# Two-layer transformer forward pass, ternary feed-forward weights, two sequences per core

A Trainium2 kernel in raw Bass for eight cores, and a series of changes to it. Each change is traced through the code, then its result is given.

The Python code fills one Queue per engine; put turns the tokens in after into semaphore waits, drops those the queue has already waited for, and returns a new token if the instruction signals. Block A normalises and projects the input and runs causal attention, block B runs the ternary feed-forward part, and blocks C and D do the second layer, ending in y_out. Generators on k.side and k.bg are stepped by k.tick, so that their instructions are queued between those of the main loops. One SBUF arena, addressed in KB, is shared by all blocks, and PSUM is handled as eight banks whose free lists carry the last reader's token. Small statistics live in six rotating slots of k.scr, drawn by emit_stats.

## The inputs

The reference program's inputs, by name, type and shape, before any split over the cores:

~~~text
L0_attn_x: float32 [16, 2048, 1024]
L0_attn_wq: float32 [1024, 256]
L0_attn_bq: float32 [256]
L0_attn_wqc: float32 [256, 896]
L0_attn_bqc: float32 [896]
L0_attn_wqr: float32 [1024, 128]
L0_attn_bqr: float32 [128]
L0_attn_wkv: float32 [1024, 256]
L0_attn_bkv: float32 [256]
L0_attn_wkr: float32 [1024, 128]
L0_attn_bkr: float32 [128]
L0_attn_wkc: float32 [256, 896]
L0_attn_bkc: float32 [896]
L0_attn_wv: float32 [256, 1024]
L0_attn_bv: float32 [1024]
L0_attn_wo: float32 [1024, 1024]
L0_attn_bo: float32 [1024]
L0_ffn_W_fc: float32 [4096, 1024]
L0_ffn_ln_w: float32 [4096]
L0_ffn_ln_b: float32 [4096]
L0_ffn_W_proj: float32 [1024, 4096]
L1_attn_w_qkv: float32 [1024, 3072]
L1_attn_w_out: float32 [1024, 1024]
L1_attn_b_out: float32 [1024]
L1_attn_mask_logits: float32 [33]
L1_ffn_q_node_w: float32 [15, 1024]
L1_ffn_q_node_b: float32 [15]
L1_ffn_q_w1: float32 [16, 1024, 64]
L1_ffn_q_b1: float32 [16, 64]
L1_ffn_q_w2: float32 [16, 64, 1024]
L1_ffn_q_b2: float32 [16, 1024]
L1_ffn_k_node_w: float32 [15, 1024]
L1_ffn_k_node_b: float32 [15]
L1_ffn_k_w1: float32 [16, 1024, 64]
L1_ffn_k_b1: float32 [16, 64]
L1_ffn_k_w2: float32 [16, 64, 1024]
L1_ffn_k_b2: float32 [16, 1024]
L1_ffn_v_node_w: float32 [15, 1024]
L1_ffn_v_node_b: float32 [15]
L1_ffn_v_w1: float32 [16, 1024, 64]
L1_ffn_v_b1: float32 [16, 64]
L1_ffn_v_w2: float32 [16, 64, 1024]
L1_ffn_v_b2: float32 [16, 1024]
~~~

## The kernel

This version passes the check below. Parts that the changes do not touch are left out, as marked.

~~~python
import math
import numpy as np
from contextlib import ExitStack
import concourse.bass as bass
import concourse.mybir as mybir
from concourse.bass_utils import run_bass_kernel_spmd
F32 = mybir.dt.float32
BF16 = mybir.dt.bfloat16
AF = mybir.ActivationFunctionType
ALU = mybir.AluOpType
AX = mybir.AxisListType
P = 128
S = 2048
D = 1024
NT = 16
NQB = 4
NSEQ = 2
NCORE = 8
EPS = 1e-5
BIG = float(2.0 ** 100)
NSCR = 6
SUM_US, TERN_US, CAST_US = 1.4, 3.0, 7.0
MXC = 112
XT_KB, K_KB, V_KB, Q_KB, WO_KB = 0, 32, 64, 97, 129
STG_KB, PT_KB, QZ_KB, POST_KB = 145, 153, 159, 179
TRI_KB, E16_KB, ONEROW_KB, MX_KB = 191, 191.25, 191.53125, 191.78125
EC_KB, SUM_KB, REC_KB, ROW_KB, G_KB, NW_KB = 192, 194, 196, 197, 199, 203
ONES_KB = 205.5
ARENA_KB = 206
class Queue:
    def __init__(self, sem, attach):
        self.sem = sem
        self.attach = attach
        self.count = 0
        self.items = []
        self.seen = {}
    def put(self, fn, after=(), signal=True, landing=None):
        most = {}
        for sem, val in flat(after):
            if val > most.get(sem.name, (sem, 0))[1]:
                most[sem.name] = (sem, val)
        waits = []
        for name, tok in most.items():
            if self.seen.get(name, 0) < tok[1]:
                self.seen[name] = tok[1]
                waits.append(tok)
        if landing is not None:
            self.items.append((fn, waits, (landing.sem, 16)))
            landing.count += 16
            return (landing.sem, landing.count)
        if signal:
            self.count += 1
            self.items.append((fn, waits, (self.sem, 1)))
            return (self.sem, self.count)
        self.items.append((fn, waits, None))
        return None
    def run(self, e):
        for fn, waits, inc in self.items:
            last = None
            if waits and self.attach and fn is not None:
                last = waits[-1]
                waits = waits[:-1]
            for sem, val in waits:
# ... lines 64 to 67 left out
            if last is not None:
                ins.wait_op(last[0], last[1], "sem-ge")
            if inc is not None:
                ins.then_inc(inc[0], inc[1])
def flat(toks):
    if toks is None:
        return
    if isinstance(toks, tuple) and len(toks) == 2 and isinstance(toks[1], int):
        yield toks
        return
    for t in toks:
        yield from flat(t)
class Landing:
    def __init__(self, sem):
        self.sem = sem
        self.count = 0
class Bank:
    def __init__(self, idx):
        self.idx = idx
        self.free = []
        self.ready = 0.0
class Side:
    def __init__(self):
        self.gens = []
    def add(self, gen):
        self.gens.append(gen)
    def step(self, n=1):
        for _ in range(n):
            for _ in range(len(self.gens)):
# ... lines 97 to 101 left out
                self.gens.append(g)
                if waits is not True:
                    break
class Ctx:
    def __init__(self, nc, stack):
        self.nc = nc
        self.stack = stack
        sem = lambda n: stack.enter_context(nc.semaphore(n))
# ... lines 110 to 115 left out
        self.arena = stack.enter_context(
            nc.sbuf_tensor("arena", [P, int(ARENA_KB * 512)], BF16))
        self.cols = stack.enter_context(nc.sbuf_tensor("cols", [P, 448], F32))
        self.ncol = 0
        self.names = {}
        self.pall = stack.enter_context(nc.psum_tensor("pall", [P, 4096], F32))
# ... lines 122 to 127 left out
    def landing(self):
        self.nland += 1
        return Landing(self.stack.enter_context(self.nc.semaphore(f"dma{self.nland}")))
    def bf(self, kb, n, p0=0, p1=P):
        o = int(round(kb * 512))
        return self.arena[p0:p1, o:o + n]
    def f32(self, kb, n, p0=0, p1=P):
        o = int(round(kb * 512))
        return self.arena[p0:p1, o:o + 2 * n].bitcast(F32)
    def col(self, n):
        o = self.ncol
        self.ncol += n
        assert self.ncol <= 448
        return self.cols[:, o:o + n]
    def named(self, name, n):
        if name not in self.names:
            self.names[name] = self.col(n)
        return self.names[name]
    def ps(self, b, n=1):
        return self.pall[:, b * 512:(b + n) * 512]
    def psbf(self, b):
        return self.pall[:, b * 512:(b + 1) * 512].bitcast(BF16)
    def mm(self, out, lhsT, rhs, start, stop, after=(), signal=False):
        return self.pe.put(lambda e: e.matmul(out, lhsT, rhs, start=start, stop=stop),
                           after, signal)
    def tr(self, out, in_, ident, after=(), signal=False):
        def f(e):
            with self.nc.allow_low_precision(reason="bf16 transpose"):
                return e.transpose(out, in_, ident)
        return self.pe.put(f, after, signal)
    def activ(self, out, in_, func, bias=0.0, scale=1.0, after=()):
        return self.act.put(
            lambda e: e.activation(out, in_, func, bias=bias, scale=scale), after)
    def tt(self, q, out, a, b, op, after=()):
        return q.put(lambda e: e.tensor_tensor(out, a, b, op), after)
    def ts(self, q, out, a, s1, s2, op0, op1=None, after=(), accum=None):
        if op1 is None:
            return q.put(lambda e: e.tensor_scalar(out, a, s1, None, op0,
                                                   accum_out=accum), after)
        return q.put(lambda e: e.tensor_scalar(out, a, s1, s2, op0, op1,
                                               accum_out=accum), after)
    def stt(self, q, out, a, s, b, op0, op1, after=()):
        return q.put(lambda e: e.scalar_tensor_tensor(out, a, s, b, op0, op1), after)
    def copy(self, q, out, in_, after=()):
        return q.put(lambda e: e.tensor_copy(out, in_), after)
    def red(self, out, in_, op, after=(), absval=None):
        return self.dve.put(
            lambda e: e.tensor_reduce(out, in_, AX.X, op, apply_absolute_value=absval),
            after)
    def memset(self, q, ap, v, after=()):
        return q.put(lambda e: e.memset(ap, v), after)
    def dmat(self, out, in_, landing, after=()):
        return self.sp.put(lambda e: e.dma_start_transpose(out, in_), after,
                           landing=landing)
    def dma(self, out, in_, landing, after=(), q=None):
        return (q or self.sp).put(lambda e: e.dma_start(out=out, in_=in_), after,
                                  landing=landing)
    def tick(self, dt, ns=1, nb=0):
        self.now += dt
        self.side.step(ns)
        self.bg.step(nb)
    def idle(self):
        self.tick(0.3, 1, 0 if self.side.gens else 1)
    def drain(self):
        while self.side.gens:
            self.idle()
    def pause(self, us):
        until = self.now + us
        while self.now < until:
            yield True
    def main(self, gen):
        while True:
            try:
                next(gen)
            except StopIteration as end:
                return end.value
            self.idle()
# ... lines 205 to 218 left out
    def give(self, banks, tok, lag):
        for b in banks:
            b.free = [tok]
            b.ready = self.now + lag
            self.xpool.append(b)
def v3(ap, a, b):
    return ap.rearrange("p (a b) -> p a b", a=a)
def dims(ap, shape):
    return bass.AP(ap.tensor, ap.offset, [list(ap.ap[0])] + shape)
def host_prep(inp):
    C = lambda x: np.ascontiguousarray(x, dtype=np.float32)
# ... lines 230 to 274 left out
def host_consts():
    C = lambda x: np.ascontiguousarray(x, dtype=np.float32)
    c = {}
    c["c_ident"] = np.eye(P, dtype=np.float32)
    DR = 128
# ... lines 280 to 327 left out
INPUTS = {
# ... lines 329 to 345 left out
CAST = ["l1f_v_w1", "l1f_v_w2", "l1f_k_w1", "l1f_k_w2",
        "l1f_q_w1", "l1f_q_w2"]
def declare(nc, k):
    d = {}
    for n, shape in INPUTS.items():
        d[n] = nc.dram_tensor(n, list(shape), F32, kind="ExternalInput").ap()
    inner = lambda n, shape, dt: nc.dram_tensor(n, shape, dt, kind="Internal").ap()
# ... lines 353 to 360 left out
    d["y_out"] = nc.dram_tensor("y_out", [NSEQ, S, D], F32, kind="ExternalOutput").ap()
# ... lines 362 to 409 left out
def emit_biases(k):
    d = k.d
    k.t_const = [k.dma(ap, d[n], k.landing()) for n, ap in k.bias.items()]
def emit_late_consts(k):
    d = k.d
    k.t_const.append(k.dma(k.nb, d["l1f_nb"], k.landing()))
    k.t_i16 = k.dma(k.i16[0:16, :], d["c_ident"][0:16, 0:16], k.landing())
    k.t_ec = k.dma(k.ec, d["c_ec"], k.landing(), q=k.gp)
    k.t_tri = [k.dma(k.tri, d["c_tri"], k.landing(), q=k.gp),
               k.dma(k.e16, d["c_e16"], k.landing(), q=k.gp)]
    k.t_mx = k.dma(k.mx, d["c_mx"], k.landing(), q=k.gp)
def land(k, name):
    if name not in k.l:
        k.l[name] = k.landing()
    return k.l[name]
def tile_rows(t):
    return slice(t * P, (t + 1) * P)
def load_resid(k, src, t, after):
    i = k.ntile % 2
    k.ntile += 1
    while k.xrbusy[i]:
        yield True
    k.xrbusy[i] = True
    tok = k.dma(k.xr[i], src[tile_rows(t), :], k.xrl[i], [after, k.xrfree[i]])
    return i, tok
def emit_stats(k, halves, after, scale=None):
    s = k.scr[k.nscr % NSCR]
    k.nscr += 1
    a = k.dve.put(lambda e: e.bn_stats(s["st"][:, 0:6], halves[0]), [after, s["free"]])
    s["free"] = []
    b = k.dve.put(lambda e: e.bn_stats(s["st"][:, 6:12], halves[1]), ())
    c = k.dve.put(lambda e: e.bn_aggr(s["ag"], s["st"]), [a, b])
    if scale is None:
        e_ = k.ts(k.dve, s["ve"], s["ag"][:, 1:2], EPS, None, ALU.add, after=c)
    else:
        f = k.ts(k.dve, s["ve"], s["ag"][:, 1:2], scale, scale, ALU.mult, ALU.mult,
                 after=c)
        e_ = k.ts(k.dve, s["ve"], s["ve"], EPS, None, ALU.add, after=f)
    r = k.tt(k.gp, s["rs"], s["ve"], k.epsneg, ALU.pow, after=[e_, k.t_ones])
    return s, c, r
def emit_norm_tile(k, src, src_tok, t, xt_free, xout, lo=None):
    s, c, r = emit_stats(k, (src[:, 0:512], src[:, 512:1024]), src_tok)
    yield from k.pause(3.0)
# ... lines 453 to 466 left out
    return done
def emit_post(k, ps, ps_tok, banks_give, t, xi, x_tok, seq, xt_free, xout, lo=None):
    s, c, r = emit_stats(k, (ps[:, 0:512], ps[:, 512:1024]), ps_tok)
    yield from k.pause(3.0)
# ... lines 471 to 481 left out
def emit_vones(k, after):
    v = dims(k.V[:, 64:65], [[130, 128], [1, 2]])
    return k.memset(k.gp, v, 1.0, after)
def emit_attention(k, tag, causal, bias_of, bias_tok, q_tok, k_tok, v_tok, finish, rate,
# ... lines 486 to 491 left out
    for qb in range(NQB):
        for c in range(8):
            nk = 4 * qb + 4 if causal else 16
            for kt in range(nk):
                off = max(0, kt - 4 * qb) * 128 if causal else 0
                steps.append((qb, c, kt, off, kt == nk - 1))
    sbank = [(k.bank[0], k.bank[1]), (k.bank[2], k.bank[3])]
    k.ob = [k.bank[4], k.bank[5]]
    pt_free = k.zone.setdefault("pt", [[], [], []])
    stg_free = k.zone.setdefault("stg", [[], []])
    sum_toks = []
    state = {"npair": 0, "sum_toks": [], "evac": [], "late": None}
    k.zone.setdefault("sum", [])
    k.zone.setdefault("rec", [])
    k.zone["rec_used"] = False
    p_tok = {}
    def emit_s(i):
        qb, c, kt, off, last = steps[i]
        s = sbank[i % 2]
        n = 512 - off
        for h in range(2):
            lhs = k.K[64 * h:64 * h + 64, c, kt * 128:(kt + 1) * 128]
            rhs = k.Q[64 * h:64 * h + 64, c, qb * 512 + off:(qb + 1) * 512]
            out = k.ps(s[h].idx)[:, off:512]
            tok = k.mm(out, lhs, rhs, True, True,
                       [s[h].free, q_tok(qb), k_tok] if True else (), h == 1)
        k.last_qk = tok
        j = i % 3
        src = v3(k.ps(s[0].idx, 2), 2, 512)[:, :, off:512]
        dst = pt[j][:, :, off:512]
        e = k.activ(dst, src, AF.Exp, bias=bias_of(qb, c), scale=0.125,
                    after=[tok, bias_tok(qb), pt_free[j]])
        s[0].free = [e]
        s[1].free = [e]
        p_tok[i] = e
        if qb == 0:
            emit_mask(i)
    def emit_mask(i):
        qb, c, kt, off, last = steps[i]
        if causal and kt >= 4 * qb:
            dd = pt[i % 3][:, :, off:off + 128]
            tri = dims(k.tri, [[0, 2], [1, 128]])
            p_tok[i] = k.tt(k.dve, dd, dd, tri, ALU.mult, [p_tok[i], k.t_tri])
    def emit_pv(i):
        qb, c, kt, off, last = steps[i]
        j = i % 3
        vb = kt * 1040 + c * 130
        for h in range(2):
            ob = k.ob[h]
            tok = k.mm(k.ps(ob.idx)[:, off:512],
                       k.V[:, vb + 2 * h:vb + 2 * h + 128], pt[j][:, h, off:512],
                       kt == 0, last,
                       [p_tok[i], v_tok] + ([ob.free] if kt == 0 else []), h == 1)
        pt_free[j] = [tok]
        if not last:
            return
        par = state["npair"] % 2
        state["npair"] += 1
        if act_copy:
            w0 = k.activ(stg[par][:, 0:512], k.ps(k.ob[0].idx), AF.Identity,
                         after=[tok, stg_free[par]])
        else:
            w0 = k.copy(k.dve, stg[par][:, 0:512], k.ps(k.ob[0].idx), [tok, stg_free[par]])
        w1 = k.copy(k.dve, stg[par][:, 512:1024], k.ps(k.ob[1].idx), [tok, stg_free[par]])
        k.ob[0].free = [w0]
        k.ob[1].free = [w1]
        swap_banks()
        qs = slice(qb * 512, (qb + 1) * 512)
        a = k.copy(k.gp, k.Q[0:64, c, qs], stg[par][0:64, 0:512], [w0])
        b = k.copy(k.dve, k.Q[64:128, c, qs], stg[par][64:128, 512:1024], [w1])
        s0 = k.dma(sums[2 * c:2 * c + 1, :], stg[par][64:65, 0:512], sl[par][0],
                   [w0, k.zone["sum"]])
        s1 = k.dma(sums[2 * c + 1:2 * c + 2, :], stg[par][63:64, 512:1024], sl[par][1],
                   [w1])
        stg_free[par] = [a, b, s0, s1]
        state["sum_toks"] += [s0, s1]
        state["evac"] += [a, b]
        if c == 7:
            state["late"] = [3, qb, state["sum_toks"], state["evac"], 0]
            state["sum_toks"] = []
            state["evac"] = []
    def swap_banks():
        ready = [b for b in k.xpool if b.ready <= k.now]
        if len(ready) < 2 or k.want:
            return
        for b in k.ob:
            b.ready = k.now + 2.0
        k.xpool, k.ob = k.ob, ready
    def emit_recip():
        n, qb, toks, evac, part = state["late"]
        if n > 0:
            state["late"][0] -= 1
            return
        if part == 0:
            while k.zone["rec_used"]:
                k.idle()
            k.zone["rec_used"] = True
        cols = slice(part * 128, (part + 1) * 128)
        def frec(e):
            with k.nc.allow_low_precision(reason="recip"):
                return e.reciprocal(k.rec[0:16, cols], sums[:, cols])
        r = k.dve.put(frec, [toks, k.zone["rec"]])
        if part < 3:
            state["late"][4] += 1
            return
        state["late"] = None
        k.zone["sum"] = [r]
        k.side.add(finish(qb, r, evac))
    for i in range(len(steps)):
        emit_s(i)
        if i >= 1 and steps[i - 1][0]:
            emit_mask(i - 1)
        if i >= 2:
            emit_pv(i - 2)
        if state["late"]:
            emit_recip()
        rs, rb = rate(steps[i][0], i, causal and steps[i][2] >= 4 * steps[i][0])
        k.tick(0.55 + 0.55 * (512 - steps[i][3]) / 512, rs, rb)
    emit_mask(len(steps) - 1)
    emit_pv(len(steps) - 2)
    emit_pv(len(steps) - 1)
    while state["late"]:
        emit_recip()
    k.zone["vfree"] = [pt_free[j][0] for j in range(3)]
def emit_finish_qb(k, qb, r, evac, w_tok, load_src, load_after, seq, xt_free, xout,
                   lo=None, after_tiles=None):
    qs = slice(qb * 512, (qb + 1) * 512)
    oks = []
    yield from k.pause(7.0 if qb == NQB - 1 else 2.0)
# ... lines 621 to 666 left out
A_KB = [dict(wq=32, wkv=36, wqr=40, wkr=44, cos=145, sin=149, wqc=153, wv=175),
        dict(wq=165, wkv=169, wqr=145, wkr=149, cos=153, sin=157, wqc=161, wv=175)]
def a_state(k, wstart):
    k.astate = {"w": {}, "xin": [None] * NT, "wstart": wstart}
def emit_a_weights(k, seq):
    d = k.d
    st = k.astate
    def wload(name, kb, kc, n, after=()):
        v = v3(k.bf(kb, kc * n), kc, n)
        tok = k.dma(v, d[name].rearrange("(c p) m -> p c m", p=P), land(k, name),
                    [st["wstart"], after], q=k.gp)
        st["w"][name] = (v, tok)
# ... lines 679 to 700 left out
def emit_a_start(k, seq, start):
    d = k.d
    st = k.astate
    st["start"] = start
    x = d["x_in"][seq]
    for t in range(NT):
        k.t_cneg = k.memset(k.dve, k.cnegs[seq][t], 0.0)
    xs = [k.f32(97 + 4 * i, 1024) for i in range(4)]
    xb = [k.bf(kb, 1024) for kb in ((G_KB, G_KB + 2, POST_KB + 8, POST_KB + 10) if seq else
                                    (52, 54, 56, 58))]
    xl = [land(k, f"pre{i}") for i in range(4)]
    bl = [land(k, f"preb{i}") for i in range(4)]
    nmr = k.named("a_nmr", 4)
    xfree = [[st["wstart"]] for _ in range(4)]
    bfree = [[st["wstart"]] for _ in range(4)]
    x_tok = {}
    def load(t):
        i = t % 4
        x_tok[t] = k.dma(xs[i], x[tile_rows(t), :], xl[i], xfree[i])
    for t in range(4):
        load(t)
    live = []
    def tile(t):
        i = t % 4
        src = xs[i]
        s, c, r = emit_stats(k, (src[:, 0:512], src[:, 512:1024]), x_tok[t])
        yield from k.pause(2.5)
        n = k.stt(k.dve, nmr[:, i:i + 1], s["ag"][:, 0:1], -1.0, s["rs"], ALU.mult,
                  ALU.mult, [c, r])
        a = k.activ(xb[i], src, AF.Identity, bias=nmr[:, i:i + 1], scale=s["rs"],
                    after=[n, bfree[i]])
        xfree[i] = [a]
        s["free"] = [a]
        if t + 4 < NT:
            load(t + 4)
        yield
        while not start and seq:
            yield True
        if seq == 0:
            yield from k.pause(1.5)
            b = k.bank[6 + t % 2]
            for dc in range(8):
                ds = slice(dc * 128, (dc + 1) * 128)
                tok = k.tr(k.psbf(b.idx)[:, ds], xb[i][:, ds], k.identb,
                           [a, k.t_identb, b.free] if dc == 0 else (), dc == 7)
            w = k.activ(k.XT[:, :, tile_rows(t)], v3(k.psbf(b.idx), 8, 128), AF.Identity,
                        after=[tok])
            b.free = [w]
            bfree[i] = [tok]
        else:
            w = k.dmat(k.XT[:, :, tile_rows(t)], xb[i], bl[i], [a, start])
            bfree[i] = [w]
        st["xin"][t] = w
        live.remove(t)
    for t in range(NT):
        while len(live) > 2:
            yield True
        live.append(t)
        k.side.add(tile(t))
        yield
def emit_block_a(k, seq, xout):
# ... lines 762 to 877 left out
    nmax = [k.named("a_q2", 4)[0:16, :],
            k.named("a_k2", 4)[0:16, :]]
    def norm_mms(c, dst, tok, first, last):
        i = state["nsq"] % 2
        state["nsq"] += 1
        sq = k.tt(k.dve, sqb[i], dst[:, c, :], dst[:, c, :], ALU.mult, [tok, sqfree[i]])
        def later():
            for nq in range(4):
                t_ = k.mm(k.ps(nq), k.e16[:, 14 - 2 * c:142 - 2 * c],
                          sqb[i][:, nq * 512:(nq + 1) * 512], first, last,
                          [sq, k.bank[nq].free, k.t_tri], nq == 3)
            sqfree[i] = [t_]
            return t_
# ... lines 891 to 953 left out
    def finish(qb, r, evac):
        while seq == 0 and qb == 3 and "qz_done" not in zone:
            yield True
        yield from emit_finish_qb(k, qb, r, evac, [t_wo, t_bo], x, lambda t: None,
                                  seq, [pe_stage1, zone.get("qz_done", [])], xout)
# ... lines 959 to 964 left out
QCOL = {}
def quant_tile(k, m, i):
    if m == 0:
        return k.d["l0f_wfcT"].rearrange("(c p) (q m) -> c q p m", p=P, q=4)[i // 4, i % 4]
    return k.d["l0f_w2T"].rearrange("(c p) m -> c p m", p=P)[i]
def quant_load(k, m, i):
    n = k.zone.setdefault("qn", 0)
    k.zone["qn"] = n + 1
    j = n % 3
    fr = k.zone.setdefault("qfree", [[], [], []])
    tok = k.dma(k.f32(QZ_KB + 4 * j, 1024), quant_tile(k, m, i), land(k, f"q{j}"), fr[j])
    return j, tok
def emit_quant_sum(k, m):
    acc = k.named(f"qacc{m}", 32)
    jobs = [quant_load(k, m, 0), quant_load(k, m, 1)]
    yield from k.pause(3.0)
    for i in range(32):
        j, tok = jobs.pop(0)
        a = k.red(acc[:, i:i + 1], k.f32(QZ_KB + 4 * j, 1024), ALU.add, [tok], absval=True)
        k.zone["qfree"][j] = [a]
        if i + 2 < 32:
            jobs.append(quant_load(k, m, i + 2))
        yield from k.pause(SUM_US)
    k.zone[f"qsum{m}"] = a
def emit_quant_thr(k, m):
    acc = k.named(f"qacc{m}", 32)
    r = k.red(acc[:, 0:1], acc, ALU.add, [k.zone[f"qsum{m}"]])
    yield
    (b,) = yield from k.take(1, True)
    tok = k.mm(k.ps(b.idx)[:, 0:1], k.ones, acc[:, 0:1], True, True, [r, b.free, k.t_ones],
               True)
    yield
    thr = k.col(2)
    a = k.ts(k.dve, thr[:, 0:1], k.ps(b.idx)[:, 0:1], 0.5 / (4096.0 * 1024.0), 0.5e-6,
             ALU.mult, ALU.add, [tok])
    n = k.ts(k.dve, thr[:, 1:2], thr[:, 0:1], -1.0, None, ALU.mult, after=[a])
    k.give([b], a, 1.5)
    k.zone[f"thr{m}"] = (thr, [a, n])
# ... lines 1003 to 1010 left out
def emit_quant_tiles(k):
# ... lines 1012 to 1066 left out
    for m in range(2):
# ... lines 1068 to 1070 left out
        for i in range(32):
# ... lines 1072 to 1076 left out
            W = k.f32(QZ_KB + 4 * j, 1024)
            halves = []
            for h in range(2):
                r = 2 * (n % 2) + h
                hs = slice(h * 512, (h + 1) * 512)
                a = k.ts(k.gp, t1[r], W[:, hs], thr[:, 1:2], None, ALU.is_lt,
                         after=[tok, tt_, t1free[r]])
                halves.append((r, hs, a))
            yield from k.pause(TERN_US)
            for r, hs, a in halves:
                b = k.stt(k.dve, ot[o][:, hs.start // 512, :], W[:, hs], thr[:, 0:1], t1[r], ALU.is_gt,
                          ALU.subtract, [tok, a, tt_, otfree[o]])
                t1free[r] = [b]
                if hs.start == 0:
                    yield
            zone["qfree"][j] = [b]
            if i + 2 < 32:
                jobs.append(quant_load(k, m, i + 2))
            if m == 0:
                c, q = i // 4, i % 4
                wv = k.d["wfc"].rearrange("q p (c m) -> q p c m", c=8)
# ... lines 1098 to 1109 left out
def emit_prep_wqf(k):
    d = k.d
    zone = k.zone
    m = k.col(2)
    dead = [zone["wo"], zone["o"], zone["stg"], zone["pt"], zone["sum"]]
    tab = v3(k.f32(155, 512), 4, 128)
    lt = [k.dma(tab[0:33, 0, :], d["c_dftc"], k.landing(), dead),
          k.dma(tab[0:33, 1, :], d["c_dfts"], k.landing(), dead),
          k.dma(m[0:33, 0:1], d["l1_mask"], k.landing()),
          k.dma(m[0:33, 1:2], d["c_dftk"], k.landing())]
    yield from k.pause(20.0)
    a = k.activ(m[0:33, 0:1], m[0:33, 0:1], AF.Exp, scale=-1.0, after=lt)
    yield
    a = k.ts(k.dve, m[0:33, 0:1], m[0:33, 0:1], 1.0, None, ALU.add, after=[a])
    a = k.dve.put(lambda e: e.reciprocal(m[0:33, 0:1], m[0:33, 0:1]), [a])
    a = k.tt(k.dve, m[0:33, 0:1], m[0:33, 0:1], m[0:33, 0:1], ALU.mult, [a])
    a = k.tt(k.dve, m[0:33, 0:1], m[0:33, 0:1], m[0:33, 1:2], ALU.mult, [a])
    b = k.ts(k.dve, tab[0:33, 2, :], tab[0:33, 0, :], m[0:33, 0:1], None, ALU.mult,
             after=[a, lt])
    c = k.ts(k.dve, tab[0:33, 3, :], tab[0:33, 1, :], m[0:33, 0:1], None, ALU.mult,
             after=[a])
    yield from k.pause(3.0)
# ... lines 1132 to 1141 left out
    k.give([bk], e1, 1.5)
    yield from k.pause(1.5)
    out = k.bf(137, 1024)
    ofree = []
    wl = [land(k, "q0"), land(k, "q1")]
    Ws = [k.f32(129 + 4 * i, 1024) for i in range(2)]
    wfree = [dead, dead]
    def load(c):
        return k.dma(Ws[c % 2], d["l1_wqT"][c * 128:(c + 1) * 128, :], wl[c % 2],
                     wfree[c % 2])
    toks = [load(0), load(1)]
    yield from k.pause(12.0)
    for c in range(8):
        W = Ws[c % 2]
        ev = []
        for hh in range(2):
            (bk,) = yield from k.take()
            for q in range(4):
# ... lines 1160 to 1175 left out
def emit_casts(k):
# ... lines 1177 to 1179 left out
    for n in CAST:
        k.cast[n] = []
        for c in range(8):
            last[c] = k.dma(k.d["h_" + n][:, c, :], k.d[n][c * 128:(c + 1) * 128, :],
                            ls[c], last[c], q=k.gp)
            k.cast[n].append(last[c])
            yield from k.pause(CAST_US)
def emit_block_b(k, seq, xin, xout):
    d = k.d
    zone = k.zone
    hb = [k.bank[0], k.bank[1], k.bank[2]]
    HG = v3(k.bf(32, 32 * 512), 32, 512)
    W2 = v3(k.bf(64, 32 * 1024), 32, 1024)
    S1 = k.f32(QZ_KB + 16, 512)
    S2 = k.f32(QZ_KB + 18, 512)
    SQ = [k.bf(NW_KB + i, 512) for i in range(2)]
    ubc = k.f32(139, 1024)
    vbc = k.f32(143, 1024)
    TY = [k.f32(147 + 4 * i, 1024) for i in range(2)]
    WF = [v3(k.bf(QZ_KB + 8 * i, 4096), 8, 512) for i in range(2)]
# ... lines 1200 to 1202 left out
    def wf_load(n):
        i = n % 2
        return k.dma(WF[i].rearrange("p a b -> p (a b)"), d["wfc"][n % 8], wl[i],
                     [wf_free[i], zone["wfc_st"]])
    wf = zone["wf"] if seq else [wf_load(0), wf_load(1)]
    sq_free = [zone.get("qz_done", []), zone.get("qz_done", [])]
    hfree = zone.get("qz_done", [])
    ty_free = [[], []]
    mu4 = k.named("b_mu", 4)
    r4 = k.named("b_r", 4)
    v4 = k.named("b_v", 4)
    slots = [(k.bank[4], k.bank[5]), (k.bank[6], k.bank[7])]
    proj_last = []
    w2_toks = []
    def w2_load(i, after):
        w2_toks.append(k.dma(W2[:, 8 * i:8 * i + 8, :], d["w2"][:, 8 * i:8 * i + 8, :],
                             land(k, f"w2_{i}"), [after, zone["w2_st"]]))
    for i in range(2):
        w2_load(i, zone["vfree"])
    kfree = [k.last_qk]
    xt_last_mm = None
    for g in range(4):
        cs = slice(g * 512, (g + 1) * 512)
        while any(xin[t] is None for t in range(4 * g, 4 * g + 4)):
            k.idle()
        xts = [xin[t] for t in range(4 * g, 4 * g + 4)]
        for hc in range(32):
# ... lines 1230 to 1249 left out
                s1 = k.tt(k.gp, S1, S1, HG[:, hc, :], ALU.add, [a, s1])
                s2 = k.tt(k.dve, S2, S2, SQ[j], ALU.add, [q, s2])
            sq_free[j] = [s2]
            k.tick(1.75, 3, 1)
            if hc == 31:
                k.drain()
            if len(w2_toks) == 2 and not k.side.gens:
                for i in range(2, 4):
                    w2_load(i, [zone["vfree"], zone["o"], zone["wo"]])
        xt_free = [tok]
        if g == 3:
            zone["t_wk"] = k.dma(v3(k.bf(QZ_KB, 8192), 8, 1024),
                                 d["l1_wk"].rearrange("(c p) m -> p c m", p=P),
                                 land(k, "c_wk"), xt_free, q=k.gp)
        if g == 0:
            lo = k.f32(147, 1024)
            bc = []
            for nm, ap, row in (("u", ubc, 0), ("v", vbc, 1), ("l", lo, 2)):
                for h in range(2):
                    src = d["uv"][32 * h + row:32 * h + row + 1, :]
                    src = bass.AP(src.tensor, src.offset, [[0, P], [1, 512]])
                    bc.append(k.dma(ap[:, h * 512:(h + 1) * 512], src,
                                    land(k, f"bc{nm}{h}"),
                                    [zone["uv_st"], zone["wo"], zone["stg"],
                                     zone["pt"]]))
            vt = k.tt(k.dve, vbc, vbc, lo, ALU.add, bc)
            ty_free = [[vt], [vt]]
        bk = k.bank[3]
        while g > 0 and bk not in k.xpool:
            k.tick(0.3, 0, 1)
        k.xpool = []
        for si, Sx in enumerate((S1, S2)):
            for t in range(4):
# ... lines 1283 to 1285 left out
        hfree = [tok]
        m = k.ts(k.dve, mu4, k.ps(3)[:, 0:4], -1.0 / 4096.0, None, ALU.mult, after=[tok])
        v_ = k.ts(k.dve, v4, k.ps(3)[:, 4:8], 1.0 / 4096.0, EPS, ALU.mult, ALU.add)
        q_ = k.tt(k.dve, r4, mu4, mu4, ALU.mult, [m])
        v_ = k.tt(k.dve, v4, v4, r4, ALU.subtract, [v_, q_])
        r_ = k.tt(k.gp, r4, v4, dims(k.epsneg, [[0, 4]]), ALU.pow, [v_])
        bk.free = [m, v_]
        k.xpool = [bk]
        if seq == 0 and g == 1:
            k.bg.add(emit_prep_wqf(k))
        for tl in range(4):
            t = 4 * g + tl
            s = slots[tl % 2]
            ps = k.ps(s[0].idx, 2)
            xi, x_tok = k.main(load_resid(k, d["z"][seq], t, [k.zt[t]]))
            for hc in range(32):
                for half in range(2):
                    hs = slice(half * 512, (half + 1) * 512)
                    tok = k.mm(ps[:, hs], HG[:, hc, tl * 128:(tl + 1) * 128],
                               W2[:, hc, hs], hc == 0, hc == 31,
                               ([a, s[half].free] if hc == 0 else []) +
                               [w2_toks[hc // 8]], hc == 31 and half == 1)
                if hc % 4 == 3:
                    k.tick(1.8, 2, 1)
            proj_last = [tok]
            ty = TY[t % 2]
            y1 = k.stt(k.dve, ty, ubc, mu4[:, tl:tl + 1], ps, ALU.mult, ALU.add,
                       [tok, m, bc, ty_free[t % 2]])
            s[0].free = [y1]
            s[1].free = [y1]
            y2 = k.stt(k.dve, ty, ty, r4[:, tl:tl + 1], vbc, ALU.mult, ALU.add, [y1, r_, vt])
            def post(t=t, ty=ty, y2=y2, xi=xi, x_tok=x_tok, xt_free=xt_free):
                def give(a_):
                    ty_free[t % 2] = [a_]
                yield from emit_post(k, ty, y2, give, t, xi, x_tok, seq, xt_free,
                                     xout)
            k.side.add(post())
# ... lines 1323 to 1327 left out
MH_KB = QZ_KB + 2
SEL_KB = (QZ_KB + 4, QZ_KB + 5, 96, QZ_KB + 6)
def load_mask(k, after):
    return k.dma(k.bf(MH_KB, 1024, 0, 80), k.d["c_mh"][2], land(k, "mhv"), after, q=k.gp)
def emit_block_c(k, seq, xin, xout):
# ... lines 1333 to 1335 left out
    WK = v3(k.bf(QZ_KB, 8192), 8, 1024)
    def wide(name):
        return d[name].rearrange("(c p) m -> p c m", p=P)
    t_wk = zone["t_wk"]
    WV = k.WO
# ... lines 1341 to 1356 left out
    for nq in range(NQB):
# ... lines 1358 to 1364 left out
        for c in range(8):
# ... lines 1366 to 1375 left out
            sq = k.tt(k.gp if nsq % 2 else k.dve, sqb[i], k.K[:, c, cs], k.K[:, c, cs],
                      ALU.mult, [a, sqfree[i], busy])
            def nm(c=c, i=i, sq=sq, nb=nb, nq=nq):
                t_ = k.mm(k.ps(nb.idx), k.e16[:, 14 - 2 * c:142 - 2 * c], sqb[i],
                          c == 0, c == 7, [sq, k.t_tri, nb.free if c == 0 else []],
# ... lines 1381 to 1406 left out
    def emit_q(qb):
        cs = slice(qb * 512, (qb + 1) * 512)
        xts = [xin[t] for t in range(4 * qb, 4 * qb + 4)]
        def wq_load(c):
            i = state["n"] % 2
            state["n"] += 1
            return i, k.dma(wqs[i].rearrange("p a b -> p (a b)"), d["wqf"][c], wql[i],
                            [wqfree[i], zone["wqf_st"], wk_done])
# ... lines 1415 to 1419 left out
        for c in range(8):
# ... lines 1421 to 1434 left out
            sq = k.tt(k.gp, sq2[c % 2], k.Q[:, c, cs], k.Q[:, c, cs], ALU.mult,
                      [a, sq2free[c % 2], wk_done])
            def nm(c=c, sq=sq):
                t_ = k.mm(k.ps(nb.idx), k.e16[:, 14 - 2 * c:142 - 2 * c],
                          sq2[c % 2], c == 0, c == 7, [sq, nbfree if c == 0 else []], True)
                sq2free[c % 2] = [t_]
                return t_
# ... lines 1442 to 1499 left out
    XLT = v3(k.bf(QZ_KB + 12, 4096), 8, 512)
    G = k.bf(G_KB, S, 0, 80)
    fr = {"xn32": [wk_done], "lob": [wk_done], "xlt": [wk_done]}
    lot = {}
    def lo_emit(src, s, xnb, a):
        f = k.ts(k.dve, xn32, src, s["ag"][:, 0:1], s["rs"], ALU.subtract, ALU.mult,
                 after=[fr["xn32"]])
        g = k.tt(k.dve, lob, xn32, xnb, ALU.subtract, [f, a, fr["lob"]])
        fr["xn32"] = [g]
        lot["tok"] = g
        return f
    def lo_tr(t):
        w = k.dmat(XLT[:, :, (t % 4) * 128:(t % 4 + 1) * 128], lob, land(k, "lot"),
                   [lot["tok"], fr["xlt"]])
        fr["lob"] = [w]
        lot[t] = w
# ... lines 1516 to 1541 left out
    def finish(qb, r, evac):
        return emit_finish_qb(k, qb, r, evac, [t_wo, t_bo], d["z"][seq],
                              lambda t: k.zt[t], seq, [xt_free[qb], wv_done], xout, lo,
                              route)
    k.zone["pt"] = [[n1, n2] for _ in range(3)]
    k.zone["stg"] = [[n1, n2], [n1, n2]]
    def qtokens(qb):
        while qb not in qtok:
            k.idle()
        return qtok[qb]
    def btokens(qb):
        while qb not in btok:
            k.idle()
        return btok[qb]
# ... lines 1556 to 1580 left out
def emit_block_d(k, seq, xin):
    d = k.d
    zone = k.zone
    W = {}
    def wload(f, i, a1, after):
        t1 = k.dma(a1, d[f"h_l1f_{f}_w{i}"], land(k, f"d_{f}{i}"),
                   [k.cast[f"l1f_{f}_w{i}"], after])
        W[(f, i)] = (a1, t1)
# ... lines 1589 to 1593 left out
    b2 = {}
    def b2load(f, kb, after):
        ap = k.bf(kb, 1024, 0, MXC)
        b2[f] = (ap, k.dma(ap, d[f"l1f_{f}_b2"], land(k, f"b2{f}"), after, q=k.gp))
    b2load("v", SUM_KB, late)
    G = k.bf(G_KB, S, 0, 80)
    HM = [v3(k.bf(STG_KB + 8 * i, 4096), 8, 512) for i in range(2)]
    hm_free = [[late], [zone["vfree"], zone["pt"], zone["q_done"]]]
    SEL = [k.bf(kb, 512, 0, MXC) for kb in SEL_KB]
    sel = zone["sel"]
    sel_st = [None] * 4
    MS = [v3(k.bf(kb, 4096), 8, 512) for kb in (QZ_KB + 12, POST_KB)]
    ms_tok = [None] * 2
    ms_free = [[], []]
    ACC = k.f32(QZ_KB + 7, 512)
    ACCB = k.bf(POST_KB + 9, 512)
# ... lines 1610 to 1612 left out
    V = v3(k.bf(V_KB, 16 * 1024), 16, 1024)
    SQ = [k.bf(POST_KB + 8 + 2 * i, 512) for i in range(2)]
    sq_free = [[], []]
    lo = min(b.idx for b in k.ob)
    hring = [k.bank[0], k.bank[1]]
    oring = [k.bank[2], k.bank[3]] + k.ob
    gt = zone["g_tok"]
    k2 = k.named("d_k2", 4)
    q2 = k.named("d_q2", 4)
    kmx = k.named("d_kmx", 1)
    nb4 = k.named("d_nb", 4)
    st = {"nh": 0, "no": 0, "ns": 1, "nsq": 0, "alt": 0}
    outtok = {"q": [], "k": [], "v": []}
    btok = {}
    def rest_of_weights(force=False):
        if ("k", 1) in W or (k.side.gens and not force):
            return
        k.drain()
        att = [late, zone["o"], zone["wo"], zone["rec"], zone["xlt_done"]]
        wload("k", 1, k.Q[:, :, 1024:2048], att)
        wload("k", 2, k.WO, att)
        b2load("q", ROW_KB, att)
# ... lines 1635 to 1645 left out
    def hidden(f, g):
        i = st["ns"] % 2
        st["ns"] += 1
        H = HM[i]
# ... lines 1650 to 1698 left out
    def out_fm(f, g, hd, dst, after, mx_dst, then):
        i, toks, _ = hd
        H = HM[i]
# ... lines 1702 to 1733 left out
        acc_free[:] = [acc]
        def norm(acc=acc):
            nb = k.bank[11 - lo]
            t_ = k.mm(k.ps(nb.idx), k.onesb, ACCB, True, True, [acc, nb.free, k.t_ones],
                      True)
            accb_free[:] = [t_]
            r = k.red(mx_dst, k.ps(nb.idx), ALU.max, [t_])
            nb.free = [r]
            then(r)
        norms.append(norm)
        outtok[f] += res
        return tok
    def out_v(g, hd):
        i, toks, _ = hd
        H = HM[i]
        w2, t2 = W[("v", 2)]
        ap, tb = b2["v"]
        slots = [(k.bank[2], k.bank[3]), (k.bank[lo], k.bank[lo + 1])]
        for tl in range(4):
            t = 4 * g + tl
            s = slots[t % 2]
            ps = k.ps(s[0].idx, 2)
            tsl = slice(tl * 128, (tl + 1) * 128)
            for half in range(2):
                hs = slice(half * 512, (half + 1) * 512)
                k.mm(ps[:, hs], SEL[g][:, tsl], ap[:, hs], True, False,
                     [tb, toks, t2, s[half].free])
                for hc in range(8):
                    tok = k.mm(ps[:, hs], H[:, hc, tsl], w2[:, hc, hs], False, hc == 7, (),
                               hc == 7)
            if t % 2:
                a = k.activ(V[:, t, :], ps, AF.Identity, after=[tok, late])
            else:
                a = k.copy(k.dve, V[:, t, :], ps, [tok, late])
            k.tick(3.9, 6)
            rest_of_weights()
            s[0].free = [a]
            s[1].free = [a]
            outtok["v"].append(a)
        hm_free[i] = [tok]
        return tok
# ... lines 1775 to 1778 left out
    def k_norm(r):
        kr.append(r)
        if len(kr) == 4:
            st["kdone"] = k.red(kmx, k2, ALU.max, kr)
    def q_norm(r, g):
        r = k.tt(k.dve, q2[:, g:g + 1], q2[:, g:g + 1], kmx, ALU.mult, [r, st["kdone"]])
        r = k.tt(k.gp, q2[:, g:g + 1], q2[:, g:g + 1], k.half, ALU.pow, [r])
        btok[g] = k.ts(k.dve, nb4[:, g:g + 1], q2[:, g:g + 1], -1.0 / 32.0, None,
                       ALU.mult, after=[r])
# ... lines 1788 to 1815 left out
    PS = [k.f32(QZ_KB + 16 + 2 * i, 512) for i in range(2)]
# ... lines 1817 to 1823 left out
    def scores(qb):
        i = qb % 2
        cs = slice(qb * 512, (qb + 1) * 512)
        acc = None
        toks = []
        for kt in range(16):
            b = sring[sstate["n"] % 4]
            sstate["n"] += 1
            for dc in range(8):
                tok = k.mm(k.ps(b.idx), k.K[:, dc, kt * 128:(kt + 1) * 128],
                           k.XT[:, dc, cs], dc == 0, dc == 7,
                           [outtok["k"], outtok["q"], b.free] if dc == 0 else (), dc == 7)
            e = k.activ(Pm[i][:, kt, :], k.ps(b.idx), AF.Exp, bias=nb4[:, qb:qb + 1],
                        scale=1.0 / 32.0, after=[tok, btok[qb], pfree[i]])
            b.free = [e]
            toks.append(e)
            if kt == 0:
                acc = k.copy(k.dve, PS[i], Pm[i][:, kt, :], [e, psfree[i]])
            else:
                acc = k.tt(k.dve, PS[i], PS[i], Pm[i][:, kt, :], ALU.add, [e, acc])
            k.tick(2.1, 1)
            if norms:
                norms.pop(0)()
        ptok[qb] = (toks, acc)
        return tok
    def values(qb):
# ... lines 1850 to 1860 left out
        for tl in range(4):
# ... lines 1862 to 1874 left out
            def post(t=t, ps=ps, s=s, tok=tok, xi=xi, x_tok=x_tok, rc=rec[i][:, tl:tl + 1],
                     r=r):
                sc, c, rr = emit_stats(k, (ps[:, 0:512], ps[:, 512:1024]), [tok, r],
                                       scale=rc)
                yield from k.pause(3.0)
                z = k.xr[xi]
                cn = k.cnegs[seq][t]
                a1 = k.tt(k.dve, sc["rs"], sc["rs"], rc, ALU.mult, [rr])
                a2 = k.stt(k.dve, z, ps, sc["rs"], z, ALU.mult, ALU.add, [a1, x_tok])
                s[0].free = [a2]
                s[1].free = [a2]
                a3 = k.stt(k.dve, sc["ve"], sc["ag"][:, 0:1], sc["rs"], cn, ALU.mult,
                           ALU.add, [a1, c])
                a4 = k.ts(k.dve, z, z, sc["ve"], None, ALU.subtract, after=[a2, a3])
                o = k.dma(d["y_out"][seq][tile_rows(t), :], z, k.xst[xi], [a4])
                k.xrfree[xi] = [o]
                k.xrbusy[xi] = False
                k.outs.append(o)
                zone["d_last"] = a4
                yield
            g = post()
            next(g)
            k.side.add(g)
        pfree[i] = [tok]
        return tok
# ... lines 1900 to 1953 left out
~~~

## The check

Each version is built for the chip and then run in the instruction-level simulator with its race detector on. The run must end, and the outputs must be finite and agree with the reference within bounds. A version can fail by a data race (a PSUM bank conflict among them), a semaphore race, a deadlock, NaN or inf, wrong values, a read of memory that it has not written, or a refusal by the build. The simulator fills memory that was never written with NaN and refuses most reads of bytes that still belong to an earlier tile.

## Change 1, to the kernel above

~~~diff
--- before.py
+++ after.py
@@ -435,8 +435,7 @@
 def emit_stats(k, halves, after, scale=None):
     s = k.scr[k.nscr % NSCR]
     k.nscr += 1
-    a = k.dve.put(lambda e: e.bn_stats(s["st"][:, 0:6], halves[0]), [after, s["free"]])
-    s["free"] = []
+    a = k.dve.put(lambda e: e.bn_stats(s["st"][:, 0:6], halves[0]), after)
     b = k.dve.put(lambda e: e.bn_stats(s["st"][:, 6:12], halves[1]), ())
     c = k.dve.put(lambda e: e.bn_aggr(s["ag"], s["st"]), [a, b])
     if scale is None:
~~~

emit_stats no longer makes its first bn_stats wait on s["free"], and no longer clears that entry. Two things are to be checked: whether the activ that reads s["rs"] as its scale always ends before the pow of the slot's next use rewrites s["rs"], and whether every other engine's reads of s["ag"] and s["ve"] end before DVE rewrites them NSCR calls later.

In tile() the reader is `a = k.activ(xb[i], src, AF.Identity, bias=nmr[:, i:i + 1], scale=s["rs"],` on ACT. The writer six draws later is gp's pow, which waits for e_ and k.t_ones. e_ hangs on bn_stats, which now waits for `after` alone. Among the tile draws, an activ reaches DVE through xfree[i]: load(t + 4) waits for activ t. `if t + 4 < NT:` ends that chain at tile 15, whose load waits for activ 11.

After tile 12 at most three tile draws follow, so three or more of the next six draws belong to other callers. Tiles of the second sequence sit on k.side and poll `while not start and seq:`, so they are queued among block D's instructions. There the post of values draws from the same k.nscr with `[tok, r]`. Neither these nor tiles 13 to 15 name activ 12, so pow is free to overwrite s["rs"] under ACT's read.

The second place holds in tile() and values: n and a3 read s["ag"] on DVE itself, and n and a1 wait for the pow that read s["ve"].

Verdict: it fails with a data race.

Result: the version failed with a data race.

~~~text
RaceCondition: Single-core race (core 0)
WRITE(cols) without proper synchronization with prior op READ(cols) which is Activation instruction #1478, but this WRITE is only synchronized with Activation instructions through #1477.
Prior Instruction I-3352 : ACT Activation wait:S[dma11]>=48 out=[dt.bfloat16@arena_set+101888:[[105472, 128], [1, 1024]]] in=[dt.float32@arena_set+24832:[[52736, 128], [1, 1024]], dt.float32@cols_set+225:[[448, 128], [1, 1]], dt.float32@cols_set+192:[[448, 128], [1, 1]], 0] func=ActivationFunctionType.Identity  update:S[act]++1
Current Instruction I-948 :  PL TensorTensor wait:S[dve]>=2123 out=[dt.float32@cols_set+192:[[448, 128], [1, 1]]] in=[dt.float32@cols_set+191:[[448, 128], [1, 1]], dt.float32@cols_set+16:[[448, 128], [1, 1]]] op=AluOpType.pow  update:S[gp]++1
  Fi
~~~

## Change 2, to the kernel above

~~~diff
--- before.py
+++ after.py
@@ -1087,8 +1087,6 @@
                 b = k.stt(k.dve, ot[o][:, hs.start // 512, :], W[:, hs], thr[:, 0:1], t1[r], ALU.is_gt,
                           ALU.subtract, [tok, a, tt_, otfree[o]])
                 t1free[r] = [b]
-                if hs.start == 0:
-                    yield
             zone["qfree"][j] = [b]
             if i + 2 < 32:
                 jobs.append(quant_load(k, m, i + 2))
@@ -1117,7 +1115,7 @@
           k.dma(tab[0:33, 1, :], d["c_dfts"], k.landing(), dead),
           k.dma(m[0:33, 0:1], d["l1_mask"], k.landing()),
           k.dma(m[0:33, 1:2], d["c_dftk"], k.landing())]
-    yield from k.pause(20.0)
+    yield
     a = k.activ(m[0:33, 0:1], m[0:33, 0:1], AF.Exp, scale=-1.0, after=lt)
     yield
     a = k.ts(k.dve, m[0:33, 0:1], m[0:33, 0:1], 1.0, None, ALU.add, after=[a])
@@ -1150,7 +1148,6 @@
         return k.dma(Ws[c % 2], d["l1_wqT"][c * 128:(c + 1) * 128, :], wl[c % 2],
                      wfree[c % 2])
     toks = [load(0), load(1)]
-    yield from k.pause(12.0)
     for c in range(8):
         W = Ws[c % 2]
         ev = []
@@ -1291,7 +1288,7 @@
         r_ = k.tt(k.gp, r4, v4, dims(k.epsneg, [[0, 4]]), ALU.pow, [v_])
         bk.free = [m, v_]
         k.xpool = [bk]
-        if seq == 0 and g == 1:
+        if seq == 0 and g == 0:
             k.bg.add(emit_prep_wqf(k))
         for tl in range(4):
             t = 4 * g + tl
~~~

The change drops a yield in emit_quant_tiles, shortens one pause and removes another in emit_prep_wqf, and starts that generator at g == 0. Two things are to be checked: whether bank 3 is never held by emit_prep_wqf while emit_block_b sums into it, and whether the bytes of tab, Ws and out are free of earlier and concurrent users from g == 0 on.

At g == 0 the readers of bank 3 are m and v_; `bk.free = [m, v_]` and `k.xpool = [bk]` follow, and only then `k.bg.add(emit_prep_wqf(k))`. From g == 1 on, `while g > 0 and bk not in k.xpool:` ticks the background until k.give has returned the bank, and `k.xpool = []` empties the pool before that group's sums. Up to the last group's sums, the generator can hold bank 3 only between one group's reads and the next group's sums.

tab lies at 155 to 157 KB, Ws at 129 to 137, out at 137 to 139. Block B uses HG at 32 to 64, W2 at 64 to 128, ubc and vbc at 139 to 147, TY and lo at 147 to 155, and WF, S1, S2 at 159 to 179: no overlap. The earlier users' tokens are in dead, taken after `k.drain()` at hc == 31 emptied k.side.

pause and yield queue no instruction. The stt still waits for `[tok, a, tt_, otfree[o]]`, the Exp for lt, and every wait names an earlier put, so no circle of waits arises.

Verdict: it passes the check.

Result: the version passed the check.

## Change 3, to the kernel above

~~~diff
--- before.py
+++ after.py
@@ -1214,11 +1214,14 @@
     slots = [(k.bank[4], k.bank[5]), (k.bank[6], k.bank[7])]
     proj_last = []
     w2_toks = []
-    def w2_load(i, after):
-        w2_toks.append(k.dma(W2[:, 8 * i:8 * i + 8, :], d["w2"][:, 8 * i:8 * i + 8, :],
-                             land(k, f"w2_{i}"), [after, zone["w2_st"]]))
-    for i in range(2):
-        w2_load(i, zone["vfree"])
+    def w2_load(i, n, after):
+        tok = k.dma(W2[:, 4 * i:4 * (i + n), :], d["w2"][:, 4 * i:4 * (i + n), :],
+                    land(k, f"w2_{i}"), [after, zone["w2_st"]])
+        w2_toks.extend([tok] * n)
+    for i in (0, 2):
+        w2_load(i, 2, zone["vfree"])
+    lo = k.f32(147, 1024)
+    bc = []
     kfree = [k.last_qk]
     xt_last_mm = None
     for g in range(4):
@@ -1253,27 +1256,22 @@
             k.tick(1.75, 3, 1)
             if hc == 31:
                 k.drain()
-            if len(w2_toks) == 2 and not k.side.gens:
-                for i in range(2, 4):
-                    w2_load(i, [zone["vfree"], zone["o"], zone["wo"]])
+            if len(w2_toks) == 4 and not k.side.gens:
+                for nm, ap, row in (("u", ubc, 0), ("v", vbc, 1), ("l", lo, 2)):
+                    for h in range(2):
+                        src = d["uv"][32 * h + row:32 * h + row + 1, :]
+                        src = bass.AP(src.tensor, src.offset, [[0, P], [1, 512]])
+                        bc.append(k.dma(ap[:, h * 512:(h + 1) * 512], src,
+                                        land(k, f"bc{nm}{h}"),
+                                        [zone["uv_st"], zone["wo"], zone["stg"],
+                                         zone["pt"]]))
+                for i in range(4, 8):
+                    w2_load(i, 1, [zone["vfree"], zone["o"], zone["wo"]])
         xt_free = [tok]
         if g == 3:
             zone["t_wk"] = k.dma(v3(k.bf(QZ_KB, 8192), 8, 1024),
                                  d["l1_wk"].rearrange("(c p) m -> p c m", p=P),
                                  land(k, "c_wk"), xt_free, q=k.gp)
-        if g == 0:
-            lo = k.f32(147, 1024)
-            bc = []
-            for nm, ap, row in (("u", ubc, 0), ("v", vbc, 1), ("l", lo, 2)):
-                for h in range(2):
-                    src = d["uv"][32 * h + row:32 * h + row + 1, :]
-                    src = bass.AP(src.tensor, src.offset, [[0, P], [1, 512]])
-                    bc.append(k.dma(ap[:, h * 512:(h + 1) * 512], src,
-                                    land(k, f"bc{nm}{h}"),
-                                    [zone["uv_st"], zone["wo"], zone["stg"],
-                                     zone["pt"]]))
-            vt = k.tt(k.dve, vbc, vbc, lo, ALU.add, bc)
-            ty_free = [[vt], [vt]]
         bk = k.bank[3]
         while g > 0 and bk not in k.xpool:
             k.tick(0.3, 0, 1)
@@ -1304,10 +1302,13 @@
                     tok = k.mm(ps[:, hs], HG[:, hc, tl * 128:(tl + 1) * 128],
                                W2[:, hc, hs], hc == 0, hc == 31,
                                ([a, s[half].free] if hc == 0 else []) +
-                               [w2_toks[hc // 8]], hc == 31 and half == 1)
+                               [w2_toks[hc // 4]], hc == 31 and half == 1)
                 if hc % 4 == 3:
                     k.tick(1.8, 2, 1)
             proj_last = [tok]
+            if t == 0:
+                vt = k.tt(k.dve, vbc, vbc, lo, ALU.add, bc)
+                ty_free = [[vt], [vt]]
             ty = TY[t % 2]
             y1 = k.stt(k.dve, ty, ubc, mu4[:, tl:tl + 1], ps, ALU.mult, ALU.add,
                        [tok, m, bc, ty_free[t % 2]])
~~~

The change splits the W2 load into six DMAs, issues the ubc, vbc and lo loads inside the hc loop, and moves vt after the first tile's matmuls. Two things are to be checked: whether w2_toks[hc // 4] is the landing of the DMA that fills W2[:, hc], and whether lo is loaded after its bytes are released and read by vt before TY[0] is written.

w2_load(0, 2) fills W2 rows 0 to 7 and w2_load(2, 2) rows 8 to 15, each extending w2_toks by two entries. The calls for i = 4 to 7 fill rows 16 to 31 four at a time and add one entry each. Entry hc // 4 is therefore the landing of the DMA that fills row hc. `len(w2_toks) == 4 and not k.side.gens` is met once: k.drain() at hc == 31 of g == 0 empties k.side, and afterwards the length is 8. All eight entries exist before the first tile's matmuls.

lo is 147 to 151 KB, inside the stg area at 145 to 153 and equal to TY[0]. Its DMAs wait for zone["stg"], zone["wo"] and zone["pt"], whose attention users have all been queued once k.side is empty. vt waits for all six entries of bc and is put at t == 0 ahead of y1.

ty_free is set to vt on the line after it, so y1, which writes TY[0], waits for vt to have read lo. y2 waits for vt before it reads vbc. Since t is 0 once per call, lo is added once.

Verdict: it passes the check.

Result: the version passed the check.

## Change 4, to the kernel above

~~~diff
--- before.py
+++ after.py
@@ -706,8 +706,7 @@
     for t in range(NT):
         k.t_cneg = k.memset(k.dve, k.cnegs[seq][t], 0.0)
     xs = [k.f32(97 + 4 * i, 1024) for i in range(4)]
-    xb = [k.bf(kb, 1024) for kb in ((G_KB, G_KB + 2, POST_KB + 8, POST_KB + 10) if seq else
-                                    (52, 54, 56, 58))]
+    xb = [k.bf(52 + 2 * i, 1024) for i in range(4)]
     xl = [land(k, f"pre{i}") for i in range(4)]
     bl = [land(k, f"preb{i}") for i in range(4)]
     nmr = k.named("a_nmr", 4)
~~~

emit_a_start now places its four xb buffers at 52 to 60 KB for both sequences, where the second sequence used G_KB and POST_KB space. Two things are to be checked: whether wstart covers the last read of k.K by scores before activ writes xb[i], and whether each dmat has read xb[i] before block A of the second sequence writes those bytes of k.K.

k.K starts at 32 KB with 4 KB per chunk, so xb at 52 to 60 KB covers chunks 5 and 6. Each matmul of scores reads `k.K[:, dc, kt * 128:(kt + 1) * 128]` and `k.XT[:, dc, cs]` for dc 0 to 7, so all four query blocks read both chunks. The activ that writes xb[i] waits for n and for bfree[i], which begins as st["wstart"].

The release of k.XT, which scores also reads, has its own gate, start, which the second sequence polls with `while not start and seq:`. That poll stands after the activ. A tile therefore queues its activ while start is still empty, with scores matmuls still to come, and wstart, stored beforehand by a_state, carries none of their tokens. ACT's FIFO puts the activ behind the Exp instructions already queued, and each Exp waits for PE only through its own kt. PE reads chunk 5 for the next kt with nothing between it and the write of xb[0].

The second place comes later: dmat waits for a and for start, so this write meets PE's reads of k.K first.

Verdict: it fails with a data race.

Result: the version failed with a data race.

~~~text
RaceCondition: Single-core race (core 0)
WRITE(arena) without proper synchronization with prior op READ(arena) which is PE instruction #10107, but this WRITE is only synchronized with PE instructions through #10101.
Prior Instruction I-16879 :  PE Matmult out=[dt.float32@pall_set+1536:[[4096, 128], [1, 512]]] in=[dt.bfloat16@arena_set+11776:[[105472, 128], [1, 512]], dt.bfloat16@arena_set+27264:[[105472, 128], [1, 128]]] start_tensor_calc=False stop_tensor_calc=False tile_size=(128, 128) tile_position=(0, 0) 
Current Instruction I-3320 : ACT Activation wait:S[dve]>=1989 out=[dt.bfloat16@arena_set+26624:[[105472, 128], [1, 1024]]] in=[dt.float32@arena_set+24832:[[52736, 128], [1, 1024]], dt.float32@cols_set+225:[[448, 128], [1, 1]], dt.float32@cols_set+144:[[448, 128], [1, 1]], 0] func=ActivationFunctionType.Identity  update:S[act]++1
~~~

## Change 5, on top of change 3

~~~diff
--- before.py
+++ after.py
@@ -505,6 +505,7 @@
     k.zone.setdefault("rec", [])
     k.zone["rec_used"] = False
     p_tok = {}
+    s_tok = {}
     def emit_s(i):
         qb, c, kt, off, last = steps[i]
         s = sbank[i % 2]
@@ -516,6 +517,11 @@
             tok = k.mm(out, lhs, rhs, True, True,
                        [s[h].free, q_tok(qb), k_tok] if True else (), h == 1)
         k.last_qk = tok
+        s_tok[i] = tok
+    def emit_exp(i):
+        qb, c, kt, off, last = steps[i]
+        s = sbank[i % 2]
+        tok = s_tok.pop(i)
         j = i % 3
         src = v3(k.ps(s[0].idx, 2), 2, 512)[:, :, off:512]
         dst = pt[j][:, :, off:512]
@@ -597,16 +603,24 @@
         state["late"] = None
         k.zone["sum"] = [r]
         k.side.add(finish(qb, r, evac))
-    for i in range(len(steps)):
+    for i in range(0, len(steps), 2):
         emit_s(i)
-        if i >= 1 and steps[i - 1][0]:
-            emit_mask(i - 1)
-        if i >= 2:
+        emit_exp(i)
+        emit_s(i + 1)
+        if i:
+            for j in (i - 2, i - 1):
+                if steps[j][0]:
+                    emit_mask(j)
             emit_pv(i - 2)
-        if state["late"]:
-            emit_recip()
-        rs, rb = rate(steps[i][0], i, causal and steps[i][2] >= 4 * steps[i][0])
-        k.tick(0.55 + 0.55 * (512 - steps[i][3]) / 512, rs, rb)
+        emit_exp(i + 1)
+        if i:
+            emit_pv(i - 1)
+        for j in (i, i + 1):
+            if state["late"]:
+                emit_recip()
+            rs, rb = rate(steps[j][0], j, causal and steps[j][2] >= 4 * steps[j][0])
+            k.tick(0.55 + 0.55 * (512 - steps[j][3]) / 512, rs, rb)
+    emit_mask(len(steps) - 2)
     emit_mask(len(steps) - 1)
     emit_pv(len(steps) - 2)
     emit_pv(len(steps) - 1)
@@ -980,12 +994,18 @@
     yield from k.pause(3.0)
     for i in range(32):
         j, tok = jobs.pop(0)
-        a = k.red(acc[:, i:i + 1], k.f32(QZ_KB + 4 * j, 1024), ALU.add, [tok], absval=True)
+        W = k.f32(QZ_KB + 4 * j, 1024)
+        if i % 3 == 2:
+            a = k.act.put(lambda e, W=W, i=i: e.activation(W, W, AF.Abs,
+                                                         accum_out=acc[:, i:i + 1]), [tok])
+            onact = a
+        else:
+            a = k.red(acc[:, i:i + 1], W, ALU.add, [tok], absval=True)
         k.zone["qfree"][j] = [a]
         if i + 2 < 32:
             jobs.append(quant_load(k, m, i + 2))
         yield from k.pause(SUM_US)
-    k.zone[f"qsum{m}"] = a
+    k.zone[f"qsum{m}"] = [a, onact]
 def emit_quant_thr(k, m):
     acc = k.named(f"qacc{m}", 32)
     r = k.red(acc[:, 0:1], acc, ALU.add, [k.zone[f"qsum{m}"]])
@@ -1188,6 +1208,9 @@
     d = k.d
     zone = k.zone
     hb = [k.bank[0], k.bank[1], k.bank[2]]
+    for b in k.ob:
+        b.ready = k.now + 2.0
+        k.xpool.append(b)
     HG = v3(k.bf(32, 32 * 512), 32, 512)
     W2 = v3(k.bf(64, 32 * 1024), 32, 1024)
     S1 = k.f32(QZ_KB + 16, 512)
@@ -1624,6 +1647,7 @@
     nb4 = k.named("d_nb", 4)
     st = {"nh": 0, "no": 0, "ns": 1, "nsq": 0, "alt": 0}
     outtok = {"q": [], "k": [], "v": []}
+    qblock = {}
     btok = {}
     def rest_of_weights(force=False):
         if ("k", 1) in W or (k.side.gens and not force):
@@ -1743,6 +1767,7 @@
             then(r)
         norms.append(norm)
         outtok[f] += res
+        qblock[g] = res
         return tok
     def out_v(g, hd):
         i, toks, _ = hd
@@ -1833,7 +1858,7 @@
             for dc in range(8):
                 tok = k.mm(k.ps(b.idx), k.K[:, dc, kt * 128:(kt + 1) * 128],
                            k.XT[:, dc, cs], dc == 0, dc == 7,
-                           [outtok["k"], outtok["q"], b.free] if dc == 0 else (), dc == 7)
+                           [outtok["k"], qblock[qb], b.free] if dc == 0 else (), dc == 7)
             e = k.activ(Pm[i][:, kt, :], k.ps(b.idx), AF.Exp, bias=nb4[:, qb:qb + 1],
                         scale=1.0 / 32.0, after=[tok, btok[qb], pfree[i]])
             b.free = [e]
@@ -1886,7 +1911,9 @@
                 s[1].free = [a2]
                 a3 = k.stt(k.dve, sc["ve"], sc["ag"][:, 0:1], sc["rs"], cn, ALU.mult,
                            ALU.add, [a1, c])
-                a4 = k.ts(k.dve, z, z, sc["ve"], None, ALU.subtract, after=[a2, a3])
+                a4 = k.ts(k.gp if seq == 0 else k.dve, z, z, sc["ve"], None, ALU.subtract,
+                          after=[a2, a3])
+                sc["free"] = [a4]
                 o = k.dma(d["y_out"][seq][tile_rows(t), :], z, k.xst[xi], [a4])
                 k.xrfree[xi] = [o]
                 k.xrbusy[xi] = False
~~~

The change pairs attention steps, moves every third quant sum to ACT, gives k.ob to k.xpool in emit_block_b, makes scores wait on qblock[qb], and moves one subtraction to gp for seq 0. Two things are to be checked: whether each emit_exp waits for the emit_pv that last read its pt buffer, and whether qblock[qb] holds the q output's tokens when scores reads k.XT.

Step i uses pt[i % 3], last read by emit_pv(i - 3). For even i, the iteration before emit_exp(i) queued emit_pv(i - 4) and emit_pv(i - 3). emit_exp(i + 1) needs emit_pv(i - 2), which stands just before it. pt_free[j] thus holds the right PE token both times. emit_s(i) waits for the Exp of step i - 2, also from the earlier iteration. The step count is even, and each step's mask precedes its emit_pv.

out_fm stores `qblock[g] = res` for k and for q. q_norm reads st["kdone"], which k_norm sets after four k groups, and norms leave by `norms.pop(0)`, so the k groups come first and q's res stands last. A group is 512 tokens, the width of cs, and btok[g] pairs g with qb in the same way.

Elsewhere, emit_quant_thr waits for `[a, onact]`, the last DVE and last ACT sum. `k.xpool = []` follows k.drain(), which ends the loan of k.ob. `sc["free"] = [a4]` keeps the slot until gp has read sc["ve"].

Verdict: it passes the check.

Result: the version passed the check.

## Change 6, to the kernel above

~~~diff
--- before.py
+++ after.py
@@ -1214,11 +1214,14 @@
     slots = [(k.bank[4], k.bank[5]), (k.bank[6], k.bank[7])]
     proj_last = []
     w2_toks = []
-    def w2_load(i, after):
-        w2_toks.append(k.dma(W2[:, 8 * i:8 * i + 8, :], d["w2"][:, 8 * i:8 * i + 8, :],
-                             land(k, f"w2_{i}"), [after, zone["w2_st"]]))
-    for i in range(2):
-        w2_load(i, zone["vfree"])
+    def w2_load(i, n, after):
+        tok = k.dma(W2[:, 4 * i:4 * (i + n), :], d["w2"][:, 4 * i:4 * (i + n), :],
+                    land(k, f"w2_{i}"), [after, zone["w2_st"]])
+        w2_toks.extend([tok] * n)
+    for i in (0, 2):
+        w2_load(i, 2, zone["vfree"])
+    lo = k.f32(147, 1024)
+    bc = []
     kfree = [k.last_qk]
     xt_last_mm = None
     for g in range(4):
@@ -1291,7 +1294,7 @@
         r_ = k.tt(k.gp, r4, v4, dims(k.epsneg, [[0, 4]]), ALU.pow, [v_])
         bk.free = [m, v_]
         k.xpool = [bk]
-        if seq == 0 and g == 1:
+        if seq == 0 and g == 0:
             k.bg.add(emit_prep_wqf(k))
         for tl in range(4):
             t = 4 * g + tl
@@ -1308,6 +1311,9 @@
                 if hc % 4 == 3:
                     k.tick(1.8, 2, 1)
             proj_last = [tok]
+            if t == 0:
+                vt = k.tt(k.dve, vbc, vbc, lo, ALU.add, bc)
+                ty_free = [[vt], [vt]]
             ty = TY[t % 2]
             y1 = k.stt(k.dve, ty, ubc, mu4[:, tl:tl + 1], ps, ALU.mult, ALU.add,
                        [tok, m, bc, ty_free[t % 2]])
~~~

The change gives w2_load a block count and issues two loads at the start, defines lo and bc early, starts emit_prep_wqf at g == 0, and adds a vt at t == 0. Two things are to be checked: whether every W2[:, hc] is loaded and awaited through w2_toks before its matmul, and whether lo is added to vbc exactly once per sequence.

The two calls w2_load(0, 2) and w2_load(2, 2) fill W2 rows 0 to 7 and 8 to 15, and `w2_toks.extend([tok] * n)` leaves four entries. The loads of the other half still stand behind `if len(w2_toks) == 2 and not k.side.gens:`. The length is 4 whenever that line runs, so rows 16 to 31 are never loaded. The matmul's `[w2_toks[hc // 8]]` has indices 0 to 3, all present, so nothing stops it.

At the first tile, hc == 16 with half 0 reads W2 elements 16384 to 16895, the bytes from 96 to 97 KB. k.V starts at 64 KB and its last column, by `vb = kt * 1040 + c * 130`, ends at element 16640, or 96.5 KB; k.Q begins at 97 KB. Half of that operand lies in the gap between them and holds no data. On a chip, rows 16 to 31 would be leftovers used as weights.

There is a second fault: the `if g == 0:` block still computes vt, so lo enters vbc twice. That only spoils values, while the matmul's read stops the first tile.

Verdict: it reads memory that it has not written, or goes out of bounds.

Result: the version read memory that it had not written, or went out of bounds.

~~~text
RuntimeError: Attempt to read data for sbuf tensor arena (id: 6) accessed memory that's partially uninitialized
~~~
